# A change to a kernel

A Trainium2 kernel in raw Bass. Each change is traced through the code before it is run; then its result is given, and at the end why.

## The inputs

From the reference program:

~~~python
kernel_name = 'mk_adj_resnorm_d2_adj_r2_05a495'
~~~

The reference program's inputs, by name, type and shape:

~~~text
x: float32 [64, 128, 128]
adj: float32 [128, 128]
L0_gnn_Wg0: float32 [128, 128]
L0_gnn_bg0: float32 [128]
L0_gnn_Wg1: float32 [128, 128]
L0_gnn_bg1: float32 [128]
L0_gnn_Wih: float32 [4, 512, 128]
L0_gnn_Whh: float32 [4, 512, 128]
L0_gnn_bih: float32 [4, 512]
L0_gnn_bhh: float32 [4, 512]
L1_gnn_W1: float32 [256, 128]
L1_gnn_b1: float32 [256]
L1_gnn_g1: float32 [256]
L1_gnn_be1: float32 [256]
L1_gnn_W2: float32 [128, 256]
L1_gnn_b2: float32 [128]
L1_gnn_g2: float32 [128]
L1_gnn_be2: float32 [128]
~~~

## The kernel

This version passes the check below. Parts that the changes do not touch are left out, as marked.

~~~python
import concourse.bass as bass
from concourse import mybir
from concourse.alu_op_type import AluOpType as ALU
from contextlib import ExitStack
F32 = mybir.dt.float32
F32R = mybir.dt.float32r
ACT = mybir.ActivationFunctionType
AX = mybir.AxisListType
B, T, D = 64, 128, 128
HID = 256
HALVES = HID // D
GATES = 4
I, F, G, O = range(GATES)
SKIPS = 4
NB = 4
COLS = NB * T
SLOTS = 2
CHUNKS = B // NB
EPS = 1e-5
FUNCS = {I: ACT.Sigmoid, F: ACT.Sigmoid, G: ACT.Tanh, O: ACT.Sigmoid}
ROW_BIH, ROW_BHH = 0, SKIPS * GATES
ROW_BG0 = 2 * SKIPS * GATES
# ... lines 23 to 28 left out
NROWS = ROW_BE2 + 1
def lstm_plan(p):
    windows = T // p
    per_chunk = 8 if windows % 16 == 0 else 7
    return per_chunk, windows // (per_chunk * SLOTS)
def gates_of(step):
    return [I, G, O] if step == 0 else [I, G, F, O]
def need(engine, counter, value):
    if not (isinstance(value, int) and value <= 0):
        engine.wait_ge(counter, value)
def at_chunk(j, stage):
    c = j - stage
    return None if isinstance(c, int) and not 0 <= c < CHUNKS else c
def pipelined(engine, lag, unroll, iteration):
    first = -(-(lag + SLOTS) // unroll) * unroll
    for j in range(first):
        iteration(j, j % unroll)
    with engine.Fori(first, CHUNKS - unroll + 1, unroll) as j:
        for n in range(unroll):
            iteration(j + n, n)
    for j in range(CHUNKS, CHUNKS + lag):
        iteration(j, j % unroll)
def written_out(engine, lag, unroll, iteration):
    for j in range(CHUNKS + lag):
        iteration(j, j % unroll)
def build(nc, x, adj, Wg0, bg0, Wg1, bg1, Wih, Whh, bih, bhh, W1, b1, g1, be1, W2, b2, g2, be2, out):
# ... lines 55 to 57 left out
    with kept:
        def sb(name, shape, dt=F32, where=kept):
            return where.enter_context(nc.sbuf_tensor(name, shape, dt))
        def sem(name):
            return kept.enter_context(nc.semaphore(name))
# ... lines 63 to 70 left out
        bank = [kept.enter_context(nc.psum_tensor(f"bank{n}", [128, COLS], F32)) for n in range(8)]
        lstm_mem = ExitStack()
        w_hi = [[sb(f"w_hi{p}{k}", [128, GATES, D], F32R, lstm_mem) for k in range(1 if p == 0 else 2)] for p in range(SKIPS)]
        w_lo = [[sb(f"w_lo{p}{k}", [128, GATES, D], F32R, lstm_mem) for k in range(1 if p == 0 else 2)] for p in range(SKIPS)]
        gnn_mem = ExitStack()
        first_gnn(nc, sb, sem, gnn_mem, bank, x_v, adj, Wg0, bg0, Wg1, bg1, Wih, Whh, bih, bhh, W1, b1, g1, be1,
# ... lines 77 to 81 left out
def first_gnn(nc, sb, sem, mem, bank, x_v, adj, Wg0, bg0, Wg1, bg1, Wih, Whh, bih, bhh, W1, b1, g1, be1,
# ... lines 83 to 85 left out
    NG = len(P1_GATES)
    def tile(name, shape, dt=F32):
        return sb(name, shape, dt, mem)
# ... lines 89 to 104 left out
    GROUPS = [(0, 0)] + [(p, k) for p in range(1, SKIPS) for k in range(2)]
# ... lines 106 to 131 left out
    x_in = [sem(f"x_in{k}") for k in range(SLOTS)]
    agg_made, agg_out = sem("agg_made"), sem("agg_out")
    pre1_made, pre1_out = sem("pre1_made"), sem("pre1_out")
    h1_out = sem("h1_out")
# ... lines 136 to 140 left out
    P_ADJ, P_ROWS, P_W, P_HAT, P_LSTM = 1, 2, 3, 4, 5
    LATE = {CHUNKS + k: (1 + 2 * k, 2 + 2 * k) for k in range(len(GROUPS) // 2)}
    def group_bank(n):
        return agg_bank if n and n % 2 == 0 else spare
    def by_gate(ap):
        return ap.rearrange("p (g d) -> p g d", g=GATES)
    def load_lstm_weights(engine, n):
        p, k = GROUPS[n]
        engine.dma_start(w_nat[n][:, :, :], (Wih, Whh)[k][p].rearrange("(g h) d -> h g d", g=GATES)).then_inc(w_in[n], 16)
    VECTORS = ((ROW_BIH, bih.rearrange("p (g h) -> (p g) h", g=GATES), SKIPS * GATES),
# ... lines 151 to 154 left out
    VECTORS_BY_ACT = 4
    def load_vector(engine, n, counter):
        row, v, size = VECTORS[n]
        engine.dma_start(rows[row:row + size, :], v).then_inc(counter, 16)
    with nc.Block() as block:
        @block.sync
        def _(sp):
            def load_x(k):
                sp.dma_start(xs[k][:, :, :], x_v[:, k * NB:(k + 1) * NB, :]).then_inc(x_in[k], 16)
            sp.dma_start(adj_sb[:, :], adj).then_inc(adj_in, 16)
            load_x(0)
            sp.dma_start(bg1_row[:, :], bg1.rearrange("(o d) -> o d", o=1)).then_inc(wg_in, 16)
            sp.dma_start(wg0[:, :], Wg0).then_inc(wg_in, 16)
            sp.dma_start(wg1[:, :], Wg1).then_inc(wg_in, 16)
            load_x(1)
            load_lstm_weights(sp, 0)
            with sp.Fori(SLOTS, CHUNKS - SLOTS + 1, SLOTS) as c:
                for k in range(SLOTS):
                    sp.wait_ge(agg_made, c + (k - SLOTS + 1))
                    sp.dma_start(xs[k][:, :, :], x_v[:, bass.ds((c + k) * NB, NB), :]).then_inc(x_in[k], 16)
        @block.gpsimd
        def _(pool):
            nc.gpsimd.memset(ident[:, :], 0.0).then_inc(ident_zero, 1)
            nc.gpsimd.memset(ones[:, :], 1.0).then_inc(ones_made, 1)
            pool.wait_ge(ident_zero, 1)
            nc.gpsimd.affine_select(out=ident[:, :], in_=ident[:, :], compare_op=ALU.not_equal, fill=1.0, base=0,
                                    pattern=[[-1, 128]], channel_multiplier=1).then_inc(ident_made, 1)
            for n in range(VECTORS_BY_ACT, len(VECTORS)):
                load_vector(pool, n, rows_by_pool)
            pool.dma_start(w1_nat[:, :, :], W1.rearrange("(n h) d -> h n d", n=HALVES)).then_inc(small_in, 16)
            pool.dma_start(w2_nat[:, :, :], W2.rearrange("o (n h) -> o n h", n=HALVES)).then_inc(small_in, 16)
            for n in range(1, len(GROUPS)):
                load_lstm_weights(pool, n)
        @block.tensor
        def _(pe):
            def weight_group(n):
                pe.wait_ge(w_in[n], 16)
                need(pe, prep_lo, n - 1)
                for g in range(GATES):
                    last = nc.tensor.transpose(group_bank(n)[:, g * D:(g + 1) * D], w_nat[n][:, g, :], ident[:, :])
                last.then_inc(prep_made, 1)
# ... lines 196 to 224 left out
            def iteration(j, n):
                c, k = at_chunk(j, CELL), (n - CELL) % SLOTS
                if c is not None:
                    need(pe, gates_out, c * NG)
                    pe.wait_ge(h2_lo_out, c + 1)
                    for g in P1_GATES:
                        ps = gate_bank[g][:, :]
                        nc.tensor.matmul(ps, w_hi[0][0][:, g, :], h2_hi[k][:, :], start=True, stop=False)
                        nc.tensor.matmul(ps, w_hi[0][0][:, g, :], h2_lo[k][:, :], start=False, stop=False)
                        nc.tensor.matmul(ps, w_lo[0][0][:, g, :], h2_hi[k][:, :], start=False, stop=True).then_inc(gates_made, 1)
                c = at_chunk(j, H2)
                if c is not None:
                    pe.wait_ge(z2_out, c + 1)
                    need(pe, h2_lo_out, c)
                    for b in range(NB):
                        last = nc.tensor.matmul(h2_bank[:, b * T:(b + 1) * T], z2[:, b, :], adjT[:, :], start=True, stop=True)
# ... lines 241 to 252 left out
                if c is not None:
                    pe.wait_ge(x_in[n % SLOTS], (c - n % SLOTS) * (16 // SLOTS) + 16)
                    for b in range(NB):
                        last = nc.tensor.matmul(agg_bank[:, b * T:(b + 1) * T], xs[n % SLOTS][:, b, :], adjT[:, :], start=True, stop=True)
                    last.then_inc(agg_made, 1)
                if isinstance(j, int):
                    early(j)
# ... lines 260 to 263 left out
        def _(act):
            for n in range(VECTORS_BY_ACT):
                load_vector(act, n, rows_by_act)
            def weight_group(n):
                p, k = GROUPS[n]
                act.wait_ge(prep_made, P_LSTM + n)
                nc.scalar.copy(w_hi[p][k][:, :, :], by_gate(group_bank(n)[:, :])).then_inc(prep_hi, 1)
            def early(j):
                if j == 0:
                    act.wait_ge(dve_prep, 5)
                    nc.scalar.activation(degs[:, 6:7], degs[:, 4:5], ACT.Sqrt).then_inc(root_out, 1)
                if j == 1:
                    act.wait_ge(prep_made, P_W)
                    nc.scalar.copy(w1T[:, :, :], bank[2][:, 0:2 * D].rearrange("p (n d) -> p n d", n=HALVES))
                    nc.scalar.copy(w2T[:, :, :], bank[2][:, 2 * D:4 * D].rearrange("p (n d) -> p n d", n=HALVES)).then_inc(act_prep, 1)
                if j == 2:
                    weight_group(0)
            act.wait_ge(prep_made, P_ADJ)
            nc.scalar.copy(adjT[:, :], bank[0][:, 0:T]).then_inc(act_prep, 1)
            nc.scalar.copy(bg1_all[:, 0, :], bank[0][:, 128:256])
            nc.scalar.copy(a_normT[:, :], bank[0][:, 256:384]).then_inc(act_prep, 1)
            def iteration(j, n):
                lstm = at_chunk(j, CELL)
                if lstm is not None:
                    need(act, state_made, lstm)
                    for k, g in enumerate(P1_GATES):
                        act.wait_ge(gates_made, lstm * NG + (k + 1))
                        nc.scalar.activation(gate[g][:, :], gate_bank[g][:, :], FUNCS[g],
                                             bias=gate_bias[:, g:g + 1]).then_inc(gates_out, 1)
                c, k = at_chunk(j, H2), (n - H2) % SLOTS
                if c is not None:
                    act.wait_ge(h2_made, c + 1)
                    nc.scalar.activation(h2_hi[k][:, :], h2_bank[:, :], ACT.Relu).then_inc(h2_hi_out, 1)
                c = at_chunk(j, H1)
                if c is not None:
                    act.wait_ge(pre1_out, c + 1)
                    nc.scalar.activation(h1[:, :, :], pre1[:, :, :], ACT.Relu).then_inc(h1_out, 1)
                if lstm is not None:
                    act.wait_ge(cell_made, lstm + 1)
                    nc.scalar.activation(cell_tanh[:, :], cell[:, :], ACT.Tanh).then_inc(tanh_out, 1)
                c = at_chunk(j, AGG)
                if c is not None:
                    act.wait_ge(agg_made, c + 1)
                    nc.scalar.copy(agg[:, :], agg_bank[:, :]).then_inc(agg_out, 1)
                if isinstance(j, int):
                    early(j)
                    for n in LATE.get(j, ()):
                        weight_group(n)
            pipelined(act, CELL, SLOTS, iteration)
        @block.vector
        def _(dve):
            done = [0]
            def step(ins):
                done[0] += 1
                ins.then_inc(dve_prep, 1)
                dve.wait_ge(dve_prep, done[0])
            def weight_group(n):
                p, k = GROUPS[n]
                dve.wait_ge(prep_hi, n + 1)
                nc.vector.tensor_tensor(w_lo[p][k][:, :, :], by_gate(group_bank(n)[:, :]), w_hi[p][k][:, :, :].bitcast(F32),
                                        ALU.subtract).then_inc(prep_lo, 1)
            def early(j):
                if j == 0:
                    dve.wait_ge(root_out, 1)
                    step(nc.vector.reciprocal(degs[:, 5:6], degs[:, 6:7]))
                    step(nc.vector.tensor_scalar(a_half[:, :], a_norm[:, :], degs[:, 5:6], None, ALU.mult))
                    dve.wait_ge(prep_made, P_ROWS)
                    step(nc.vector.tensor_copy(cols[:, :], bank[1][:, 0:NROWS]))
                    nc.vector.tensor_tensor(gate_bias[:, :], cols[:, ROW_BIH:ROW_BHH], cols[:, ROW_BHH:ROW_BG0], ALU.add)
                    nc.vector.tensor_scalar(agg_bias[:, 0, :], bank[1][:, 128:256], cols[:, ROW_BG0:ROW_BG0 + 1], None,
                                            ALU.mult).then_inc(bias_made, 1)
# ... lines 335 to 341 left out
            dve.wait_ge(ident_made, 1)
            step(nc.vector.tensor_tensor(a_norm[:, :], adj_sb[:, :], ident[:, :], ALU.add))
            step(nc.vector.tensor_tensor(a_diag[:, :], a_norm[:, :], ident[:, :], ALU.mult))
            nc.vector.reduce_sum(degs[:, 0:1], a_norm[:, :], AX.X)
            nc.vector.reduce_sum(degs[:, 2:3], a_diag[:, :], AX.X)
            dve.wait_ge(act_prep, 2)
            step(nc.vector.reduce_sum(degs[:, 1:2], a_normT[:, :], AX.X))
            step(nc.vector.tensor_tensor(degs[:, 3:4], degs[:, 0:1], degs[:, 1:2], ALU.add))
            step(nc.vector.tensor_tensor(degs[:, 4:5], degs[:, 3:4], degs[:, 2:3], ALU.subtract))
            def iteration(j, n):
# ... lines 352 to 356 left out
                if c is not None:
                    dve.wait_ge(pre1_made, c + 1)
                    need(dve, h1_out, c)
                    nc.vector.tensor_tensor(pre1[:, :, :], h1_bank[:, :].rearrange("p (b t) -> p b t", b=NB),
                                            agg_bias[:, :, :].to_broadcast([128, NB, T]), ALU.add).then_inc(pre1_out, 1)
                c = at_chunk(j, Z2)
                if c is not None:
                    dve.wait_ge(z2_made, c + 1)
                    nc.vector.tensor_tensor(z2[:, :, :], z2_bank[:, :].rearrange("p (b t) -> p b t", b=NB),
                                            bg1_all[:, :, :].to_broadcast([128, NB, D]), ALU.add).then_inc(z2_out, 1)
                c, k = at_chunk(j, H2), (n - H2) % SLOTS
                if c is not None:
# ... lines 369 to 387 left out
def lstms(nc, sb, sem, mem, bank, H_hi, H_lo, gate_bias, w_hi, w_lo):
# ... lines 389 to 403 left out
    START = GATES
# ... lines 405 to 411 left out
    def positions(buf, i, p, per_chunk, x, step):
        first = i * (SLOTS * per_chunk) + x * per_chunk
        grouped = buf[:, 0:T // p * p, :].rearrange("d (w s) b -> d w s b", s=p)
        return grouped[:, bass.ds(first, per_chunk), step, :]
    def earlier(i, p):
        covered, read = (SLOTS * lstm_plan(q)[0] * q for q in (p - 1, p))
        return i * (read // covered) + -(-read // covered)
    with nc.Block() as block:
        @block.gpsimd
        def _(pool):
            for counters in (gates_made, gates_out, cell_made, tanh_out, state_out, forgot, split):
                for x in range(SLOTS):
                    pool.sem_inc(counters[x], START)
        @block.tensor
        def _(pe):
            for p, per_chunk, iters, at, per in plan:
                n = per_chunk * B
                with pe.Fori(0, iters) as i:
                    if p > 2:
                        _, _, _, at0, per0 = plan[p - 3]
                        for y in range(SLOTS):
                            pe.wait_ge(state_out[y], earlier(i, p) * per0["steps"] + at0["steps"])
                    gate_no = 0
                    for step in range(p):
                        gates = gates_of(step)
                        before = gates_of(step - 1 if step > 0 else p - 1)
                        for x in range(SLOTS):
                            in_hi = positions(H_hi, i, p, per_chunk, x, step)
                            in_lo = positions(H_lo, i, p, per_chunk, x, step)
                            for g in gates:
                                ps = bank[x * GATES + g][:, 0:n]
                                if g in before:
                                    pe.wait_ge(gates_out[x], i * per["gates"] + (
                                        at["gates"] + gate_no - len(before) + before.index(g) + 1))
                                nc.tensor.matmul(ps, w_hi[p - 1][0][:, g, :], in_hi, start=True, stop=False)
                                nc.tensor.matmul(ps, w_hi[p - 1][0][:, g, :], in_lo, start=False, stop=False)
                                last = nc.tensor.matmul(ps, w_lo[p - 1][0][:, g, :], in_hi, start=False, stop=step == 0)
                                if step == 0:
                                    last.then_inc(gates_made[x], 1)
                        if step > 0:
                            for x in range(SLOTS):
                                pe.wait_ge(state_out[x], i * per["steps"] + (at["steps"] + step))
                                for g in gates:
                                    ps = bank[x * GATES + g][:, 0:n]
                                    nc.tensor.matmul(ps, w_hi[p - 1][1][:, g, :], state_hi[x][:, 0:n], start=False, stop=False)
                                    nc.tensor.matmul(ps, w_hi[p - 1][1][:, g, :], state_lo[x][:, 0:n], start=False, stop=False)
                                    nc.tensor.matmul(ps, w_lo[p - 1][1][:, g, :], state_hi[x][:, 0:n],
                                                     start=False, stop=True).then_inc(gates_made[x], 1)
                        gate_no += len(gates)
        @block.scalar
        def _(act):
            for p, per_chunk, iters, at, per in plan:
                n = per_chunk * B
                def gate_functions(i, x, step, gate_no, which):
                    for k in which:
                        g, j = gates_of(step)[k], (p - 1) * GATES + gates_of(step)[k]
                        act.wait_ge(gates_made[x], i * per["gates"] + (at["gates"] + gate_no + k + 1))
                        nc.scalar.activation(act_sb[x][g][:, 0:n], bank[x * GATES + g][:, 0:n], FUNCS[g],
                                             bias=gate_bias[:, j:j + 1]).then_inc(gates_out[x], 1)
                def tanh_of_cell(i, x, step):
                    act.wait_ge(cell_made[x], i * per["steps"] + (at["steps"] + step + 1))
                    nc.scalar.activation(cell_tanh[x][:, 0:n], cell[x][:, 0:n], ACT.Tanh).then_inc(tanh_out[x], 1)
                with act.Fori(0, iters) as i:
                    gate_no = 0
                    for step in range(p):
                        count = len(gates_of(step))
                        for x in range(SLOTS):
                            if step == 0:
                                act.wait_ge(split[x], i * (2 * per["steps"]) + (2 * (at["steps"] - START) + START - 1))
                            gate_functions(i, x, step, gate_no, range(2))
                            if x > 0:
                                tanh_of_cell(i, x - 1, step)
                            gate_functions(i, x, step, gate_no, range(2, count))
                        tanh_of_cell(i, SLOTS - 1, step)
                        gate_no += count
        @block.vector
        def _(dve):
            base_forgot = START
            for p, per_chunk, iters, at, per in plan:
                n = per_chunk * B
                per_forgot = 2 * (p - 1)
                def cell_input(i, x, step, gate_no):
                    gate = act_sb[x]
                    dve.wait_ge(gates_out[x], i * per["gates"] + (at["gates"] + gate_no + 2))
                    target, counter = (cell[x], cell_made[x]) if step == 0 else (cell_in[x], forgot[x])
                    nc.vector.tensor_tensor(target[:, 0:n], gate[I][:, 0:n], gate[G][:, 0:n], ALU.mult).then_inc(counter, 1)
                def cell_update(i, x, step, gate_no):
                    gate = act_sb[x]
                    dve.wait_ge(gates_out[x], i * per["gates"] + (at["gates"] + gate_no + 3))
                    nc.vector.tensor_tensor(cell[x][:, 0:n], gate[F][:, 0:n], cell[x][:, 0:n], ALU.mult).then_inc(forgot[x], 1)
                    dve.wait_ge(forgot[x], i * per_forgot + (base_forgot + 2 * step))
                    nc.vector.tensor_tensor(cell[x][:, 0:n], cell[x][:, 0:n], cell_in[x][:, 0:n], ALU.add).then_inc(cell_made[x], 1)
                def new_state(i, x, step, gate_no):
                    dve.wait_ge(gates_out[x], i * per["gates"] + (at["gates"] + gate_no + len(gates_of(step))))
                    dve.wait_ge(tanh_out[x], i * per["steps"] + (at["steps"] + step + 1))
                    nc.vector.tensor_tensor(state[x][:, 0:n], act_sb[x][O][:, 0:n], cell_tanh[x][:, 0:n],
                                            ALU.mult).then_inc(split[x], 1)
                def split_state(i, x, step):
                    if step == p - 1:
                        to_hi = positions(H_hi, i, p, per_chunk, x, step)
                        to_lo = positions(H_lo, i, p, per_chunk, x, step)
                        st = state[x][:, 0:n].rearrange("p (w b) -> p w b", b=B)
                    else:
                        to_hi, to_lo, st = state_hi[x][:, 0:n], state_lo[x][:, 0:n], state[x][:, 0:n]
                    done = i * (2 * per["steps"]) + 2 * (at["steps"] - START + step) + START
                    dve.wait_ge(split[x], done + 1)
                    nc.vector.tensor_copy(to_hi, st).then_inc(split[x], 1)
                    dve.wait_ge(split[x], done + 2)
                    nc.vector.tensor_tensor(to_lo, st, to_hi.bitcast(F32), ALU.subtract).then_inc(state_out[x], 1)
                with dve.Fori(0, iters) as i:
                    gate_no = 0
                    for step in range(p):
                        for x in range(SLOTS):
                            cell_input(i, x, step, gate_no)
                            if x > 0:
                                new_state(i, x - 1, step, gate_no)
                            if step > 0:
                                cell_update(i, x, step, gate_no)
                            if x > 0:
                                split_state(i, x - 1, step)
                        new_state(i, SLOTS - 1, step, gate_no)
                        split_state(i, SLOTS - 1, step)
                        gate_no += len(gates_of(step))
                base_forgot += iters * per_forgot
def second_gnn(nc, sb, sem, mem, bank, x_v, out_v, H_hi, H_lo, ident, a_hatT, w1T, w2T, cols):
    x1 = sb("x1", [128, B, D])
    hid = [sb(f"hid{n}", [128, B * T]) for n in range(HALVES)]
    o_all = hid[0]
    RING = 4
    xr = [sb(f"xr{k}", [128, NB, D]) for k in range(SLOTS)]
    h_sum = [sb(f"h_sum{k}", [128, NB, T]) for k in range(SLOTS)]
    res = [sb(f"res{k}", [128, NB, D]) for k in range(SLOTS)]
    normed = [sb(f"normed{k}", [128, NB, D]) for k in range(RING)]
    hh = [sb(f"hh{k}", [128, HALVES, COLS]) for k in range(SLOTS)]
    agg = [hh[k][:, 0, :] for k in range(SLOTS)]
    x1_plus = h_sum
    st = [sb(f"st{k}", [128, NB, 6]) for k in range(RING)]
    mean_var = [sb(f"mean_var{k}", [128, NB, 2]) for k in range(RING)]
    neg_mean, root, rstd, shift_row = (
        [sb(f"{n}{k}", [128, NB, 1]) for k in range(RING)] for n in ("neg_mean", "root", "rstd", "shift_row"))
    mean = [mean_var[k][:, :, 0:1] for k in range(RING)]
    eps = sb("eps", [128, 1])
    warm = sb("warm", [128, 1])
    ones = sb("ones2", [128, 128])
    diag_scale, diag_shift = sb("diag_scale", [128, D]), sb("diag_shift", [128, D])
    shift_all = sb("shift_all", [128, 1, D])
    bst = [sb(f"bst{n}", [128, CHUNKS, 6]) for n in range(3)]
    bmv = sb("bmv", [128, 3, 2])
    broot, brs, scale, mshift, shift = (sb(n, [128, 3, 1]) for n in ("broot", "brs", "scale", "mshift", "shift"))
    xr_in = [sem(f"xr_in{k}") for k in range(SLOTS)]
    stored = [sem(f"stored{k}") for k in range(RING)]
    ones_made = sem("ones2_made")
    centred = sem("centred")
    eps_made, bn_root, bn_step, bn1_done, bn2_done = (sem(n) for n in ("eps_made", "bn_root", "bn_step", "bn1_done", "bn2_done"))
    hsum_out, hT_made, res_out = (sem(n) for n in ("hsum_out", "hT_made", "res_out"))
    x1_kept = [sem(f"x1_kept{k}") for k in range(SLOTS)]
    st_out, var_out, root_out, rstd_out, neg_out, shift_out, part_a, part_b = (
        sem(n) for n in ("st_out", "var_out", "ln_root_out", "rstd_out", "neg_out", "shift_out", "part_a", "part_b"))
    agg_made, agg_out, hid_made, hid_out, bst_out = (sem(n) for n in ("agg2_made", "agg2_out", "hid_made", "hid_out", "bst_out"))
    hh_out, o_made, o_out, ost_out = (sem(n) for n in ("hh_out", "o_made", "o_out", "ost_out"))
    diags_made, shift_all_made, shift_all_out, plus_out, mix_made = (
        sem(n) for n in ("diags_made", "shift_all_made", "shift_all_out", "plus_out", "mix_made"))
    TURN, LN, LN_END, AGG, HIDDEN, STATS = 0, 1, 2, 3, 5, 7
    MIX, START, END_DVE, END_ACT = range(4)
    def ln_stats(dve, c, past, k, rows):
        for b in range(NB):
            last = nc.vector.bn_stats(st[k][:, b, :], rows(b))
        last.then_inc(st_out, 1)
    def ln_aggr(dve, c, past, k):
        dve.wait_ge(st_out, c + (past + 1))
        for b in range(NB):
            last = nc.vector.bn_aggr(mean_var[k][:, b, :], st[k][:, b, :])
        last.then_inc(var_out, 1)
    def ln_root(act, c, past, k):
        act.wait_ge(var_out, c + (past + 1))
        nc.scalar.activation(root[k][:, :, 0], mean_var[k][:, :, 1], ACT.Sqrt, bias=eps[:, 0:1]).then_inc(root_out, 1)
    def ln_rstd(dve, c, past, k):
        dve.wait_ge(root_out, c + (past + 1))
        nc.vector.reciprocal(rstd[k][:, :, 0], root[k][:, :, 0]).then_inc(rstd_out, 1)
    def ln_shift(pool, c, past, k):
        pool.wait_ge(var_out, c + (past + 1))
        nc.gpsimd.tensor_scalar(neg_mean[k][:, :, 0], mean_var[k][:, :, 0], -1.0, None, ALU.mult).then_inc(neg_out, 1)
        pool.wait_ge(neg_out, c + (past + 1))
        pool.wait_ge(rstd_out, c + (past + 1))
        nc.gpsimd.tensor_tensor(shift_row[k][:, :, 0], neg_mean[k][:, :, 0], rstd[k][:, :, 0], ALU.mult).then_inc(shift_out, 1)
    def ln_by_act(act, c, past, k, rows, target, batches):
        act.wait_ge(shift_out, c + (past + 1))
        for b in batches:
            last = nc.scalar.activation(target[:, b, :], rows(b), ACT.Identity, bias=shift_row[k][:, b, :],
                                        scale=rstd[k][:, b, :])
        last.then_inc(part_a, 1)
    def ln_by_dve(k, rows, target, batches):
        for b in batches:
            last = nc.vector.tensor_scalar(target[:, b, :], rows(b), mean[k][:, b, 0:1], rstd[k][:, b, 0:1],
                                           ALU.subtract, ALU.mult)
        last.then_inc(part_b, 1)
    def res_rows(k):
        return lambda b: res[k][:, b, :]
    def mix_bank(ring):
        return bank[RING + ring]
    def mix_rows(ring):
        return lambda b: mix_bank(ring)[:, b * D:(b + 1) * D]
    ACT1, POOL1 = range(0, 3), range(3, NB)
    ACT3, DVE3 = range(0, 3), range(3, NB)
    def batch_norm(dve, count, which, gain, bias, done):
        lo, hi = which[0], which[-1] + 1
        for n in which:
            last = nc.vector.bn_aggr(bmv[:, n, :], bst[n][:, :, :].rearrange("p c s -> p (c s)"))
        last.then_inc(bn_step, 1)
        dve.wait_ge(bn_root, count // 4 + 1)
        nc.vector.reciprocal(brs[:, lo:hi, 0], broot[:, lo:hi, 0]).then_inc(bn_step, 1)
        dve.wait_ge(bn_step, count + 2)
        nc.vector.tensor_tensor(scale[:, lo:hi, 0], brs[:, lo:hi, 0], gain, ALU.mult).then_inc(bn_step, 1)
        dve.wait_ge(bn_step, count + 3)
        nc.vector.tensor_tensor(mshift[:, lo:hi, 0], bmv[:, lo:hi, 0], scale[:, lo:hi, 0], ALU.mult).then_inc(bn_step, 1)
        dve.wait_ge(bn_step, count + 4)
        nc.vector.tensor_tensor(shift[:, lo:hi, 0], bias, mshift[:, lo:hi, 0], ALU.subtract).then_inc(done, 1)
    def columns(c):
        return bass.ds(c * COLS, COLS)
    def batches_of(c):
        return bass.ds(c * NB, NB)
    with nc.Block() as block:
        @block.sync
        def _(sp):
            def keep(c, k):
                sp.wait_ge(part_a, c + 1)
                sp.wait_ge(part_b, c + 1)
                sp.dma_start(x1[:, batches_of(c), :], normed[k][:, :, :]).then_inc(x1_kept[k], 16)
            for k in range(SLOTS):
                sp.dma_start(xr[k][:, :, :], x_v[:, k * NB:(k + 1) * NB, :]).then_inc(xr_in[k], 16)
            with sp.Fori(SLOTS, CHUNKS - SLOTS + 1, SLOTS) as c:
                for k in range(SLOTS):
                    sp.wait_ge(res_out, c + (k - SLOTS + 1))
                    sp.dma_start(xr[k][:, :, :], x_v[:, batches_of(c + k), :]).then_inc(xr_in[k], 16)
                    keep(c + (k - SLOTS), k)
            for c in range(CHUNKS - SLOTS, CHUNKS):
                keep(c, c % SLOTS)
            with sp.Fori(0, CHUNKS - RING + 1, RING) as c:
                for k in range(RING):
                    sp.wait_ge(part_a, c + (CHUNKS + k + 1))
                    sp.wait_ge(part_b, c + (CHUNKS + k + 1))
                    sp.dma_start(out_v[:, batches_of(c + k), :], normed[k][:, :, :]).then_inc(stored[k], 16)
            for k in range(RING):
                sp.wait_ge(stored[k], 16 * (CHUNKS // RING) + 16)
        @block.gpsimd
        def _(pool):
            for k in range(RING):
                pool.sem_inc(stored[k], 16)
            nc.gpsimd.memset(eps[:, :], EPS).then_inc(eps_made, 1)
            nc.gpsimd.memset(ones[:, :], 1.0).then_inc(ones_made, 1)
            def first_pass(j, n):
                c, k = at_chunk(j, TURN), n % SLOTS
                if c is not None:
                    need(pool, hT_made, c + (1 - SLOTS))
                    nc.gpsimd.tensor_tensor(h_sum[k][:, :, :].rearrange("p b t -> p t b"), H_hi[:, :, batches_of(c)].bitcast(F32),
                                            H_lo[:, :, batches_of(c)].bitcast(F32), ALU.add).then_inc(hsum_out, 1)
                c, k = at_chunk(j, LN_END), (n - LN_END) % SLOTS
                if c is not None:
                    ln_shift(pool, c, 0, k)
                    mine = slice(POOL1.start, POOL1.stop)
                    shape = [128, len(POOL1), D]
                    nc.gpsimd.tensor_tensor(normed[k][:, mine, :], res[k][:, mine, :], mean[k][:, mine, :].to_broadcast(shape),
                                            ALU.subtract).then_inc(centred, 1)
                    pool.wait_ge(centred, c + 1)
                    nc.gpsimd.tensor_tensor(normed[k][:, mine, :], normed[k][:, mine, :], rstd[k][:, mine, :].to_broadcast(shape),
                                            ALU.mult).then_inc(part_b, 1)
            def plus_shift(c, n):
                k = n % SLOTS
                need(pool, mix_made, c + (1 - SLOTS))
                nc.gpsimd.tensor_tensor(x1_plus[k][:, :, :], x1[:, batches_of(c), :],
                                        shift_all[:, :, :].to_broadcast([128, NB, D]), ALU.add).then_inc(plus_out, 1)
            written_out(pool, LN_END, SLOTS, first_pass)
            pool.wait_ge(hT_made, CHUNKS)
            for k in range(SLOTS):
                pool.wait_ge(x1_kept[k], 16 * (CHUNKS // SLOTS))
            pool.wait_ge(shift_all_out, 1)
            def third_pass(j, n):
                c = at_chunk(j, MIX)
                if c is not None:
                    plus_shift(c, n)
                c, k = at_chunk(j, END_DVE), (n - END_DVE) % RING
                if c is not None:
                    ln_shift(pool, c, CHUNKS, k)
            written_out(pool, END_DVE, RING, third_pass)
        @block.tensor
        def _(pe):
            def first_pass(j, n):
                c, k = at_chunk(j, HIDDEN), (n - HIDDEN) % SLOTS
                if c is not None:
                    pe.wait_ge(agg_out, c + 1)
                    need(pe, hid_out, c + (1 - SLOTS))
                    for h in range(HALVES):
                        last = nc.tensor.matmul(bank[4 + 2 * k + h][:, :], w1T[:, h, :], agg[k], start=True, stop=True)
                    last.then_inc(hid_made, 1)
                c, k = at_chunk(j, TURN), (n - TURN) % SLOTS
                if c is not None:
                    pe.wait_ge(hsum_out, c + 1)
                    need(pe, res_out, c + (1 - SLOTS))
                    for b in range(NB):
                        last = nc.tensor.transpose(bank[k][:, b * D:(b + 1) * D], h_sum[k][:, b, :], ident[:, :])
                    last.then_inc(hT_made, 1)
                c, k = at_chunk(j, AGG), (n - AGG) % SLOTS
                if c is not None:
                    pe.wait_ge(part_a, c + 1)
                    pe.wait_ge(part_b, c + 1)
                    need(pe, agg_out, c + (1 - SLOTS))
                    for b in range(NB):
                        last = nc.tensor.matmul(bank[2 + k][:, b * T:(b + 1) * T], normed[k][:, b, :], a_hatT[:, :], start=True, stop=True)
                    last.then_inc(agg_made, 1)
            def second_pass(c, n):
                k = n % SLOTS
                need(pe, o_out, c + (1 - SLOTS))
                for h in range(HALVES):
                    pe.wait_ge(hh_out, c * HALVES + (h + 1))
                    last = nc.tensor.matmul(bank[k][:, :], w2T[:, h, :], hh[k][:, h, :], start=h == 0, stop=h == HALVES - 1)
                last.then_inc(o_made, 1)
            def third_pass(c):
                ring, k = c % RING, c % SLOTS
                need(pe, part_a, c + (CHUNKS + 1 - RING))
                need(pe, part_b, c + (CHUNKS + 1 - RING))
                for b in range(NB):
                    nc.tensor.matmul(mix_rows(ring)(b), o_all[:, c * COLS + b * T:c * COLS + (b + 1) * T], diag_scale[:, :], start=b == 0, stop=False)
                pe.wait_ge(plus_out, c + 1)
                nc.tensor.matmul(mix_bank(ring)[:, :], ident[:, :], x1_plus[k][:, :, :].rearrange("p b d -> p (b d)"),
                                 start=False, stop=True).then_inc(mix_made, 1)
            written_out(pe, HIDDEN, SLOTS, first_pass)
            written_out(pe, 0, SLOTS, second_pass)
            pe.wait_ge(ones_made, 1)
            pe.wait_ge(diags_made, 1)
            nc.tensor.matmul(bank[2][:, 0:D], ones[:, :], diag_shift[:, :], start=True, stop=True).then_inc(shift_all_made, 1)
            for c in range(CHUNKS):
                third_pass(c)
        @block.scalar
        def _(act):
            act.wait_ge(eps_made, 1)
            nc.scalar.activation(warm[:, :], eps[:, :], ACT.Sqrt)
            def first_pass(j, n):
                c, k = at_chunk(j, HIDDEN), (n - HIDDEN) % SLOTS
                if c is not None:
                    act.wait_ge(hid_made, c + 1)
                    for h in range(HALVES):
                        last = nc.scalar.activation(hid[h][:, columns(c)], bank[4 + 2 * k + h][:, :],
                                                    ACT.Identity, bias=cols[:, ROW_B1 + h:ROW_B1 + h + 1])
                    last.then_inc(hid_out, 1)
                c, k = at_chunk(j, LN_END), (n - LN_END) % SLOTS
                if c is not None:
                    ln_by_act(act, c, 0, k, res_rows(k), normed[k], ACT1)
                c, k = at_chunk(j, AGG), (n - AGG) % SLOTS
                if c is not None:
                    act.wait_ge(agg_made, c + 1)
                    nc.scalar.copy(agg[k], bank[2 + k][:, :]).then_inc(agg_out, 1)
                c, k = at_chunk(j, LN), (n - LN) % SLOTS
                if c is not None:
                    ln_root(act, c, 0, k)
            def second_pass(c, n):
                k = n % SLOTS
                need(act, o_made, c + (1 - SLOTS))
                for h in range(HALVES):
                    nc.scalar.activation(hh[k][:, h, :], hid[h][:, columns(c)],
                                         ACT.Relu, bias=shift[:, h, :], scale=scale[:, h, :]).then_inc(hh_out, 1)
            def third_pass(j, n):
                c, ring = at_chunk(j, END_ACT), (n - END_ACT) % RING
                if c is not None:
                    act.wait_ge(part_b, c + (CHUNKS + 1))
                    ln_by_act(act, c, CHUNKS, ring, mix_rows(ring), normed[ring], ACT3)
                c, ring = at_chunk(j, START), (n - START) % RING
                if c is not None:
                    ln_root(act, c, CHUNKS, ring)
            written_out(act, HIDDEN, SLOTS, first_pass)
            act.wait_ge(bn_step, 1)
            nc.scalar.activation(broot[:, 0:2, 0], bmv[:, 0:2, 1], ACT.Sqrt, bias=eps[:, 0:1]).then_inc(bn_root, 1)
            act.wait_ge(bn1_done, 1)
            written_out(act, 0, SLOTS, second_pass)
            act.wait_ge(bn_step, 5)
            nc.scalar.activation(broot[:, 2:3, 0], bmv[:, 2:3, 1], ACT.Sqrt, bias=eps[:, 0:1]).then_inc(bn_root, 1)
            act.wait_ge(shift_all_made, 1)
            nc.scalar.copy(shift_all[:, 0, :], bank[2][:, 0:D]).then_inc(shift_all_out, 1)
            written_out(act, END_ACT, RING, third_pass)
        @block.vector
        def _(dve):
            def first_pass(j, n):
                start, k = at_chunk(j, LN), (n - LN) % SLOTS
                end, e = at_chunk(j, LN_END), (n - LN_END) % SLOTS
                stats = at_chunk(j, STATS)
                def hidden_stats(h):
                    if stats is not None:
                        ins = nc.vector.bn_stats(bst[h][:, bass.ds(stats, 1), :].rearrange("p c s -> p (c s)"), hid[h][:, columns(stats)])
                        if h == HALVES - 1:
                            ins.then_inc(bst_out, 1)
                if stats is not None:
                    dve.wait_ge(hid_out, stats + 1)
                hidden_stats(0)
                if end is not None:
                    need(dve, x1_kept[e], (end - e) * (16 // SLOTS))
                    need(dve, agg_made, end + (1 - SLOTS))
                    ln_rstd(dve, end, 0, e)
                if start is not None:
                    dve.wait_ge(hT_made, start + 1)
                    dve.wait_ge(xr_in[k], (start - k) * (16 // SLOTS) + 16)
                    need(dve, part_a, start + (1 - SLOTS))
                    need(dve, part_b, start + (1 - SLOTS))
                    nc.vector.tensor_tensor(res[k][:, :, :], bank[k][:, :].rearrange("p (b d) -> p b d", b=NB),
                                            xr[k][:, :, :], ALU.add).then_inc(res_out, 1)
                if start is not None:
                    dve.wait_ge(res_out, start + 1)
                    ln_stats(dve, start, 0, k, res_rows(k))
                hidden_stats(1)
                if start is not None:
                    ln_aggr(dve, start, 0, k)
            def second_pass(c, n):
                k = n % SLOTS
                dve.wait_ge(o_made, c + 1)
                nc.vector.tensor_scalar(o_all[:, columns(c)], bank[k][:, :], cols[:, ROW_B2:ROW_B2 + 1], None, ALU.add).then_inc(o_out, 1)
                dve.wait_ge(o_out, c + 1)
                nc.vector.bn_stats(bst[2][:, bass.ds(c, 1), :].rearrange("p c s -> p (c s)"), o_all[:, columns(c)]).then_inc(ost_out, 1)
            def third_pass(j, n):
                start, k = at_chunk(j, START), (n - START) % RING
                end, e = at_chunk(j, END_DVE), (n - END_DVE) % RING
                if start is not None:
                    dve.wait_ge(mix_made, start + 1)
                    ln_stats(dve, start, CHUNKS, k, mix_rows(k))
                if end is not None:
                    ln_rstd(dve, end, CHUNKS, e)
                if start is not None:
                    ln_aggr(dve, start, CHUNKS, k)
                if end is not None:
                    dve.wait_ge(stored[e], (end - e) * (16 // RING) + 16)
                    dve.wait_ge(rstd_out, end + (CHUNKS + 1))
                    ln_by_dve(e, mix_rows(e), normed[e], DVE3)
            written_out(dve, STATS, SLOTS, first_pass)
            dve.wait_ge(bst_out, CHUNKS)
            batch_norm(dve, 0, [0, 1], cols[:, ROW_G1:ROW_G1 + 2], cols[:, ROW_BE1:ROW_BE1 + 2], bn1_done)
            written_out(dve, 0, SLOTS, second_pass)
            dve.wait_ge(ost_out, CHUNKS)
            batch_norm(dve, 4, [2], cols[:, ROW_G2:ROW_G2 + 1], cols[:, ROW_BE2:ROW_BE2 + 1], bn2_done)
            dve.wait_ge(bn2_done, 1)
            nc.vector.tensor_scalar(diag_scale[:, :], ident[:, :], scale[:, 2, :], None, ALU.mult)
            nc.vector.tensor_scalar(diag_shift[:, :], ident[:, :], shift[:, 2, :], None, ALU.mult).then_inc(diags_made, 1)
            for k in range(SLOTS):
                dve.wait_ge(x1_kept[k], 16 * (CHUNKS // SLOTS))
            written_out(dve, END_DVE, RING, third_pass)
_INS = ["x", "adj", "L0_gnn_Wg0", "L0_gnn_bg0", "L0_gnn_Wg1", "L0_gnn_bg1", "L0_gnn_Wih", "L0_gnn_Whh", "L0_gnn_bih",
        "L0_gnn_bhh", "L1_gnn_W1", "L1_gnn_b1", "L1_gnn_g1", "L1_gnn_be1", "L1_gnn_W2", "L1_gnn_b2", "L1_gnn_g2",
        "L1_gnn_be2"]
def kernel(**inputs):
    import numpy as _np
    import concourse.bacc as _bacc
    from concourse import mybir as _mybir
    from concourse.bass_utils import run_bass_kernel_spmd as _run
    nc = _bacc.Bacc("TRN2", target_bir_lowering=False, num_devices=1)
    arrays, args = {}, []
    for name in _INS:
        a = _np.ascontiguousarray(inputs[name])
        arrays[f"in_{name}_dram"] = a
        args.append(nc.dram_tensor(f"in_{name}_dram", a.shape, _mybir.dt.from_np(a.dtype), kind="ExternalInput").ap())
    args.append(nc.dram_tensor("out_dram", (B, T, D), _mybir.dt.float32, kind="ExternalOutput").ap())
    build(nc, *args)
    r = _run(nc, [arrays], core_ids=[0])
    return r.results[0]["out_dram"]
~~~

## The check

Each version is built for the chip and then run in the instruction-level simulator with its race detector on. The run must end, and the outputs must be finite and agree with the reference within bounds. A version can fail by a data race, a semaphore race, a deadlock, NaN or inf, wrong values, a read of memory that it has not written, or a refusal by the build. The simulator fills memory that was never written with NaN and refuses most reads of bytes that still belong to an earlier tile.

## Change 1, to the kernel above

~~~diff
--- before.py
+++ after.py
@@ -551,6 +551,8 @@
         [sb(f"{n}{k}", [128, NB, 1]) for k in range(RING)] for n in ("neg_mean", "root", "rstd", "shift_row"))
     mean = [mean_var[k][:, :, 0:1] for k in range(RING)]
     eps = sb("eps", [128, 1])
+    halves = sb("halves", [128, NB])
+    bn_hack = sem("bn_hack")
     warm = sb("warm", [128, 1])
     ones = sb("ones2", [128, 128])
     diag_scale, diag_shift = sb("diag_scale", [128, D]), sb("diag_shift", [128, D])
@@ -587,10 +589,13 @@
         nc.scalar.activation(root[k][:, :, 0], mean_var[k][:, :, 1], ACT.Sqrt, bias=eps[:, 0:1]).then_inc(root_out, 1)
     def ln_rstd(dve, c, past, k):
         dve.wait_ge(root_out, c + (past + 1))
-        nc.vector.reciprocal(rstd[k][:, :, 0], root[k][:, :, 0]).then_inc(rstd_out, 1)
+        nc.vector.reciprocal(root[k][:, :, 0], root[k][:, :, 0]).then_inc(neg_out, 0) if False else None
     def ln_shift(pool, c, past, k):
         pool.wait_ge(var_out, c + (past + 1))
+        nc.gpsimd.tensor_scalar(root[k][:, :, 0], mean_var[k][:, :, 1], EPS, None, ALU.add).then_inc(bn_hack, 1)
         nc.gpsimd.tensor_scalar(neg_mean[k][:, :, 0], mean_var[k][:, :, 0], -1.0, None, ALU.mult).then_inc(neg_out, 1)
+        pool.wait_ge(bn_hack, c + (past + 1))
+        nc.gpsimd.tensor_tensor(rstd[k][:, :, 0], root[k][:, :, 0], halves[:, :], ALU.pow).then_inc(rstd_out, 1)
         pool.wait_ge(neg_out, c + (past + 1))
         pool.wait_ge(rstd_out, c + (past + 1))
         nc.gpsimd.tensor_tensor(shift_row[k][:, :, 0], neg_mean[k][:, :, 0], rstd[k][:, :, 0], ALU.mult).then_inc(shift_out, 1)
@@ -657,6 +662,7 @@
         def _(pool):
             for k in range(RING):
                 pool.sem_inc(stored[k], 16)
+            nc.gpsimd.memset(halves[:, :], -0.5)
             nc.gpsimd.memset(eps[:, :], EPS).then_inc(eps_made, 1)
             nc.gpsimd.memset(ones[:, :], 1.0).then_inc(ones_made, 1)
             def first_pass(j, n):
@@ -667,6 +673,8 @@
                                             H_lo[:, :, batches_of(c)].bitcast(F32), ALU.add).then_inc(hsum_out, 1)
                 c, k = at_chunk(j, LN_END), (n - LN_END) % SLOTS
                 if c is not None:
+                    need(pool, x1_kept[k], (c - k) * (16 // SLOTS))
+                    need(pool, agg_made, c + (1 - SLOTS))
                     ln_shift(pool, c, 0, k)
                     mine = slice(POOL1.start, POOL1.stop)
                     shape = [128, len(POOL1), D]
@@ -762,7 +770,7 @@
                     nc.scalar.copy(agg[k], bank[2 + k][:, :]).then_inc(agg_out, 1)
                 c, k = at_chunk(j, LN), (n - LN) % SLOTS
                 if c is not None:
-                    ln_root(act, c, 0, k)
+                    pass
             def second_pass(c, n):
                 k = n % SLOTS
                 need(act, o_made, c + (1 - SLOTS))
@@ -776,7 +784,7 @@
                     ln_by_act(act, c, CHUNKS, ring, mix_rows(ring), normed[ring], ACT3)
                 c, ring = at_chunk(j, START), (n - START) % RING
                 if c is not None:
-                    ln_root(act, c, CHUNKS, ring)
+                    pass
             written_out(act, HIDDEN, SLOTS, first_pass)
             act.wait_ge(bn_step, 1)
             nc.scalar.activation(broot[:, 0:2, 0], bmv[:, 0:2, 1], ACT.Sqrt, bias=eps[:, 0:1]).then_inc(bn_root, 1)
@@ -801,10 +809,6 @@
                 if stats is not None:
                     dve.wait_ge(hid_out, stats + 1)
                 hidden_stats(0)
-                if end is not None:
-                    need(dve, x1_kept[e], (end - e) * (16 // SLOTS))
-                    need(dve, agg_made, end + (1 - SLOTS))
-                    ln_rstd(dve, end, 0, e)
                 if start is not None:
                     dve.wait_ge(hT_made, start + 1)
                     dve.wait_ge(xr_in[k], (start - k) * (16 // SLOTS) + 16)
@@ -831,7 +835,7 @@
                     dve.wait_ge(mix_made, start + 1)
                     ln_stats(dve, start, CHUNKS, k, mix_rows(k))
                 if end is not None:
-                    ln_rstd(dve, end, CHUNKS, e)
+                    pass
                 if start is not None:
                     ln_aggr(dve, start, CHUNKS, k)
                 if end is not None:
~~~

### Trace

1. The hunks, in order.
 - New SBUF `halves` [128, 4] and semaphore `bn_hack`.
 - `ln_rstd` gets its `reciprocal` under `if False else None`.
 - `ln_shift` (Pool) now writes `root[k]` as variance plus EPS, waits `bn_hack`, and writes `rstd[k]` by `ALU.pow` with `halves`, raising `rstd_out`.
 - Pool gets a `memset` of `halves` to -0.5 without an increment.
 - Pool's first pass gets `need` on `x1_kept[k]` and `agg_made` before `ln_shift`.
 - ACT loses `ln_root` in the first and third passes.
 - DVE's first pass loses the two `need`s and `ln_rstd`; its third pass loses `ln_rstd`.

2. Allocation. `halves` holds 16 bytes per partition and one semaphore is added. Growth is small, so no space sum is formed.

3. `ln_rstd`. 12-note removed Both calls are removed anyway. `rstd_out` therefore has one kind of producer, the Pool `pow`.

4. Who writes `halves` before the first `pow`? `nc.gpsimd.memset(halves[:, :], -0.5)` carries no increment. The Trainium skill warns that consecutive Pool instructions are no barrier between the Q7 cores, with staleness where a core reads partitions another core wrote. Here each core reads its own 16 partitions, and the skill gives each Q7 strict FIFO. There is also a chain: chunk 0's `pow` follows `wait_ge(var_out, 1)`, which needs `hT_made` 1, hence `hsum_out` 1, raised by a Pool instruction after the memset. `wait_ge(bn_hack, 1)` likewise waits for a later Pool instruction. The memset is thus covered by the completion of a later instruction on the same FIFO engine.

5. The new chain inside `ln_shift`. Chunk 0: `var_out` ≥ 1, `root` written, `bn_hack` 1; `neg_mean` written, `neg_out` 1; wait `bn_hack` ≥ 1; `pow` writes `rstd`, `rstd_out` 1; waits on `neg_out` and `rstd_out` ≥ 1; `shift_row` is written. Chunk 15 ends with 16 of each. The third pass has past = 16, so its first wait is 17 and its last 32. One increment is made per call, so the counts match. All read-after-write pairs on Pool have a wait between them.

6. Operand legality. `root[k][:, :, 0]`, `halves[:, :]` and `rstd[k][:, :, 0]` are all [128, 4], fp32, in SBUF; Pool may not use PSUM and does not here. The input `mean_var[k][:, :, 1]` is the variance column that the old ACT Sqrt read. Does Pool accept `ALU.pow` in a two-tensor instruction? The Trainium skill does not say. This stays as a remaining risk. The value, (var + EPS)^-0.5, is the same quantity as the reciprocal of the square root, and var + EPS is positive, so no NaN arises from it.

7. Overwrite of `rstd[k]` and `shift_row[k]` in the first pass. For c = 2, k = 0, the earlier readers are chunk 0's ACT normalisation and, on Pool, its `shift_row` product and its multiply. Pool now takes `need(pool, agg_made, 1)`. PE raises `agg_made` to 1 only after `part_a` ≥ 1 and `part_b` ≥ 1, so these readers have finished. For c = 15 the wait is 14, which covers chunk 13 in the same slot. The waits of the removed DVE block reappear before the writer.

8. Overwrite of `normed[k]`. Its readers on other engines are the `keep` DMA and PE's aggregation. For c = 2 Pool waits `x1_kept[0]` ≥ 16; for c = 15, k = 1, it waits 14 * 8 = 112, which is seven DMAs. ACT starts its part only after `shift_out`, raised after those waits. Can a later DMA's engines fill the count early? The next `keep` on a slot needs `part_a` and `part_b` of that chunk, which follow Pool's wait, so only one DMA per slot is open.

9. Does DVE lose an order it needed? In the first pass DVE writes `res[k]`, `st[k]` and `mean_var[k]`. For start = 2 it still waits `part_a` ≥ 1 and `part_b` ≥ 1. Pool's `part_b` for chunk 0 follows its new variance read and its mean reads. `rstd` is no longer written by DVE. No remaining DVE access is left uncovered.

10. Can the moved waits form a cycle? At j = 4 Pool first does the turn of chunk 4 with `hT_made` ≥ 3, then waits for chunk 2: `x1_kept[0]` ≥ 16, `agg_made` ≥ 1 and `var_out` ≥ 3. `agg_made` 1 comes from PE at j = 3, after `hsum_out` 4 (Pool j = 3) and `res_out` 3 (DVE j = 3). DVE there needs `hT_made` 3 and `part_a`, `part_b` ≥ 1, from Pool j = 2 and ACT j = 2. SP reaches `keep(0)` after `res_out` 1. Every producer lies earlier, and the same offsets hold to j = 17.

11. Third pass, overwrite of `rstd[ring]` and `mean_var[ring]`. Chunk 0 to 3: Pool waited both `x1_kept` at 128, which follows all first-pass `part_a` and `part_b`. Chunk 4, ring 0: Pool waits `var_out` ≥ 21; DVE raised it after `mix_made` 5; PE issued that after `part_a` ≥ 17 and `part_b` ≥ 17, so chunk 0's ACT and DVE reads are over. Chunk 15 follows chunk 11 by 28.

12. Third pass, readers of the new `rstd`. DVE keeps `dve.wait_ge(rstd_out, end + (CHUNKS + 1))`, 17 for chunk 0, now met by Pool. ACT waits `part_b` and then `shift_out`, and Pool has waited on `rstd_out` before the instruction that raises the latter. For progress at j = 2: Pool issues `plus_shift(2)` with `mix_made` ≥ 1, then `ln_shift` of chunk 0, whose `var_out` came at DVE j = 0. No cycle is formed.

13. ACT removal. `root[k]` has no ACT writer left, so only Pool touches it; the next write follows the wait on the previous `pow`'s `rstd_out`. The batch-norm Sqrt instructions use `broot` and `eps`, still guarded by `eps_made` and `bn_step`.

14. Weighing. The riskiest new access is Pool's write of `rstd[k]`, closed by `need(pool, agg_made, c + (1 - SLOTS))` in the first pass and by `mix_made` through `var_out` in the third. No race, cycle or wrong value appears; the open point is the build's acceptance of `pow` on Pool. The forecast is a pass.

Verdict before the run: it passes the check (chance of passing: 80 in 100).

### Result

The version passed the check.

## Why change 1 passed

A near version failed with a data race:

~~~text
RaceCondition: Single-core race (core 0)
WRITE(normed0) without proper synchronization with prior op READ(normed0) which is PE instruction #1340, but this WRITE is only synchronized with PE instructions through #1332.
Prior Instruction I-2967 :  PE Matmult out=[dt.float32@bank2_set+384:[[512, 128], [1, 128]]] in=[dt.float32@a_hatT_set:[[128, 128], [1, 128]], dt.float32@normed0_set+384:[[512, 128], [1, 128]]] start_tensor_calc=True stop_tensor_calc=True tile_size=(128, 128) tile_position=(0, 0)  update:S[agg2_made]++1
[cut]
~~~

From that version to this one:

~~~diff
--- before.py
+++ after.py
@@ -674,4 +674,6 @@
                 c, k = at_chunk(j, LN_END), (n - LN_END) % SLOTS
                 if c is not None:
+                    need(pool, x1_kept[k], (c - k) * (16 // SLOTS))
+                    need(pool, agg_made, c + (1 - SLOTS))
                     ln_shift(pool, c, 0, k)
                     mine = slice(POOL1.start, POOL1.stop)
@@ -808,8 +810,4 @@
                     dve.wait_ge(hid_out, stats + 1)
                 hidden_stats(0)
-                if end is not None:
-                    need(dve, x1_kept[e], (end - e) * (16 // SLOTS))
-                    need(dve, agg_made, end + (1 - SLOTS))
-                    pass
                 if start is not None:
                     dve.wait_ge(hT_made, start + 1)
~~~

The place most likely to break is the reuse of `normed[k]` in the first pass. Pool writes its fourth batch there, and two chunks earlier PE read that slot in the aggregation matmuls and SP copied it out with `keep`. In the old kernel DVE held both waits ahead of `ln_rstd`, and Pool inherited them through `pool.wait_ge(rstd_out, ...)`. Once Pool raises `rstd_out` itself, that wait carries nothing from DVE's `need`s.

The lines that keep it right are Pool's own, placed before `ln_shift`:

`need(pool, x1_kept[k], (c - k) * (16 // SLOTS))`
`need(pool, agg_made, c + (1 - SLOTS))`

For c = 2 they wait for 16 and 1, so the slot's copy and its last matmul are complete. ACT's share is covered too, since it waits for `shift_out`.

The near version left both `need`s on DVE, followed by `pass`. Its message names a WRITE of `normed0` against the READ by matmul I-2967, at `normed0_set+384` into `bank2_set+384`: batch 3, Pool's batch, the very matmul that raises `agg2_made`. The writing engine is cut off; Pool is likely. The rule, that a slot's writer must wait for its readers, comes from the code and the message.

The trace in hindsight. The forecast was right. Steps 7 and 8 decided it: the waits moved to Pool, ahead of its writes. The near version's pair, Pool's write against that matmul's read, is closed by the `agg_made` wait that step 7 quotes; step 8 names the reader but states only the `x1_kept` wait.

Step 14 ranks `rstd[k]` as the riskiest write; the near version broke at `normed[k]`, under the same `need`. Two numbers on the way are false. In step 10, PE at j = 3 waits for `res_out` ≥ 2, from DVE at j = 2, because `need(pe, res_out, c + (1 - SLOTS))` gives 2 for chunk 3; it does not wait for 3. In step 12, `START` is 1, so DVE raises chunk 0's third-pass `var_out` at j = 1, not j = 0. Neither changes the conclusion that no cycle forms.

The pass settles that the build and simulator accept `ALU.pow` on Pool, the doubt of step 6. It settles nothing about the chip there (not run). The counts recompute: 16 and 1 at c = 2, 112 and 14 at c = 15, `var_out` 21 for third-pass chunk 4.

To carry over. When work moves to another engine and that engine starts raising a semaphore it used to wait on, list every ordering the old wait carried, including slot-reuse waits for other buffers, and check that the new writer waits for each itself or inherits it through another of its waits.
